# A change to a kernel

A Trainium2 kernel in raw Bass. Each change is traced through the code before it is run; then its result is given, and at the end why.

## The inputs

The reference program's inputs, by name, type and shape:

~~~text
x: float32 [16, 100, 512]
ctx_2048: float32 [16, 361, 512]
mask_1xSxS2_ff0: float32 [1, 100, 361]
L0_attn_w_q: float32 [512, 512]
L0_attn_w_k: float32 [512, 512]
L0_attn_w_v: float32 [512, 512]
L0_attn_w_o: float32 [512, 512]
L0_xattn_Wq: float32 [512, 2048]
L0_xattn_bq: float32 [2048]
L0_xattn_Wk: float32 [512, 512]
L0_xattn_bk: float32 [512]
L0_xattn_Wv: float32 [512, 512]
L0_xattn_bv: float32 [512]
L0_xattn_Wo: float32 [2048, 512]
L0_xattn_qn_w: float32 [128]
L0_xattn_kn_w: float32 [128]
L0_ffn_router_w: float32 [512, 8]
L0_ffn_router_b: float32 [8]
L0_ffn_expert_w: float32 [8, 512, 512]
L0_ffn_expert_b: float32 [8, 512]
L0_ffn_proj_w: float32 [512, 512]
L0_ffn_proj_b: float32 [512]
L0_ffn_norm_w: float32 [512]
~~~

## The kernel

This version passes the check below. Parts that the changes do not touch are left out, as marked.

~~~python
from contextlib import ExitStack
import concourse.bass as bass
from concourse import mybir
F32 = mybir.dt.float32
F32R = mybir.dt.float32r
U32 = mybir.dt.uint32
BF16 = mybir.dt.bfloat16
I32 = mybir.dt.int32
ALU = mybir.AluOpType
ACT = mybir.ActivationFunctionType
AX = mybir.AxisListType
P = 128
B, S, D = 16, 100, 512
DC = D // P
# ... lines 15 to 19 left out
XH, XKV, XHD = 16, 4, 128
XG = XH // XKV
SE = 361
KC, KT = 3, 121
SEP = KC * KT
SEQ = SE + 1
# ... lines 26 to 31 stand in the diff
def wait(eng, sem, value):
    if not isinstance(value, int) or value > 0:
        eng.wait_ge(sem, value)
def product3(eng, out, lhi, llo, rhi, rlo, terms, first=True, last=True):
# ... lines 36 to 38 left out
    for c in terms:
        for l, r in ((lhi, rhi), (lhi, rlo), (llo, rhi)):
            mm = eng.matmul(out, lhsT=l(c), rhs=r(c), start=first and k == 0, stop=last and k == n - 1)
            k += 1
    return mm
def self_attention_phase(nc, sem, x_nat, xT, w_q, w_k, w_v, w_o, Wq, bq, qn_w, kn_w, causal, ident, x1_d, q_d):
    with ExitStack() as ctx:
        def sb(name, shape, dt=F32):
            return ctx.enter_context(nc.sbuf_tensor(name, shape, dt))
# ... lines 48 to 57 left out
        stage = sb("a_stage", [P, 2, DC, D])
# ... lines 59 to 79 left out
        junk = sb("a_junk", [S, XG * XHD])
# ... lines 81 to 85 left out
        consts, w_raw, w_hi, w_lo = sem("a_consts"), [sem("a_w_raw0"), sem("a_w_raw1")], sem("a_w_hi"), sem("a_w_lo")
# ... lines 87 to 93 left out
        pt_done, pt_ev, v_done, v_ev = sem("pt_done"), sem("pt_ev"), sem("v_done"), sem("v_ev")
# ... lines 95 to 101 left out
        pieces = [(w_v, wvh[:], wvl[:]), (w_o, woh[:], wol[:])]
# ... lines 103 to 257 left out
        def _(act):
            def split_hi(n):
                act.wait_ge(w_raw[n % 2], 16 * (n // 2 + 1))
                act.activation(pieces[n][1], stage[:, n % 2], ACT.Copy).then_inc(w_hi, 1)
# ... lines 262 to 322 left out
        def _(dve):
            def split_lo(n):
                dve.wait_ge(w_hi, n + 1)
                dve.tensor_tensor(pieces[n][2], stage[:, n % 2], pieces[n][1].bitcast(F32),
                                  ALU.subtract).then_inc(w_lo, 1)
# ... lines 328 to 369 left out
            def body(i, par, pair):
# ... lines 371 to 413 left out
                if front:
                    dve.wait_ge(oT_hi, i + 1)
                    dve.tensor_tensor(oTl[:].rearrange("p c t -> p (c t)"), bank[7][:, 0:DC * S],
                                      oTh[:].bitcast(F32).rearrange("p c t -> p (c t)"),
                                      ALU.subtract).then_inc(oT_lo, 1)
# ... lines 419 to 421 left out
                if front:
# ... lines 423 to 430 left out
                    wait(dve, x1_out, 16 * i)
# ... lines 432 to 444 left out
        def _(pool):
# ... lines 446 to 452 left out
            def body(i, par, pair):
# ... lines 454 to 471 left out
                if front:
                    pool.wait_ge(mv_set, i + 1)
                    pool.tensor_tensor(rstd[:], mv[:, 1:2], ln_eps_s[0:S, :], ALU.add).then_inc(rstd_set, 1)
# ... lines 475 to 484 stand in the diff
        bv_s = sb("b_bv", [P, XKV])
        half_s = sb("b_half", [P, XG])
        rms_eps_s = sb("b_rms_eps", [P, XG])
# ... lines 488 to 503 stand in the diff
        pTh, pTl = sb("b_pTh", [KT, KC, XG * S], F32R), sb("b_pTl", [KT, KC, XG * S], F32R)
        oTh, oTl = sb("b_oTh", [P, XKV, XG * S], F32R), sb("b_oTl", [P, XKV, XG * S], F32R)
        x1_s, y_s = sb("b_x1", [S, D]), sb("b_y", [S, D])
        stat, mv, rstd = sb("b_stat", [S, 6]), sb("b_mv", [S, 2]), sb("b_rstd", [S, 1])
        bank = [ctx.enter_context(nc.psum_tensor(f"b_bank{k}", [P, 512], F32)) for k in range(8)]
        s_bank, t_bank, o_bank, kv_bank, y_bank = bank[0:2], bank[2:4], bank[4], bank[5:7], bank[7]
        consts, set_up = sem("b_consts"), sem("b_set_up")
        w_raw, w_hi, w_lo = [sem("b_w_raw0"), sem("b_w_raw1")], sem("b_w_hi"), sem("b_w_lo")
# ... lines 512 to 516 left out
        v_done, v_hi, v_lo = sem("b_v_done"), sem("b_v_hi"), sem("b_v_lo")
        k_done, k_ev, k_ss, k_rs, k_rdy = sem("k_done"), sem("k_ev"), sem("k_ss"), sem("k_rs"), sem("k_rdy")
        kt_done, kt_hi, kt_lo = sem("kt_done"), sem("kt_hi"), sem("kt_lo")
        y_done, ysum, stat_set, mv_set = sem("b_y_done"), sem("b_ysum"), sem("b_stat_set"), sem("b_mv_set")
        rstd_set, x2_rdy, x1_in, x2_out = sem("b_rstd_set"), sem("x2_rdy"), sem("x1_in"), sem("x2_out")
# ... lines 522 to 527 stand in the diff
        logits_s, rank_s, cst = router_logits(stage), router_ranks(stage), route_consts(stage)
        pieces = []
        for w, h, l, n in ((Wk, Wkh, Wkl, DC), (Wv, Wvh, Wvl, DC), (Wo, Woh, Wol, XH)):
            pieces += [(w[:, c:c + 2], h[:, c:c + 2], l[:, c:c + 2]) for c in range(0, n, 2)]
# ... lines 532 to 554 left out
        def _(sp):
            def load_ctx(jn, c):
                if c == 0:
                    wait(sp, ctx_lo, 3 * jn)
                if c == 2:
                    sp.wait_ge(ctx_lo, 3 * jn + 1)
                src = ctxT[bass.ds(KC * jn + c, 1)].rearrange("a p c t -> p (a c) t")
                sp.dma_start(ctxr[:, c % 2], src).then_inc(ctx_in[c % 2], 16)
            def load_q(n, slot, free):
                wait(sp, s_done, free)
                src = q_d[bass.ds(n, 1)].rearrange("a p h t -> p (a h) t")
                sp.dma_start(q_s[:, slot].bitcast(F32), src).then_inc(q_in[slot], 16)
            def load_weights(n):
                if n >= 2:
                    sp.wait_ge(w_lo, n - 1)
                sp.dma_start(stage[:, n % 2], pieces[n][0]).then_inc(w_raw[n % 2], 16)
# ... lines 571 to 573 left out
            sp.dma_start(bk_s[:], bk.partition_broadcast(KT)).then_inc(consts, 16)
            sp.dma_start(ident_s[:], ident).then_inc(consts, 16)
            load_ctx(0, 1)
            load_q(0, 0, 0)
            sp.dma_start(mask_s[:], mask).then_inc(consts, 16)
            sp.dma_start(bv_s[:], bv).then_inc(consts, 16)
# ... lines 580 to 582 left out
            def body(j, par):
                first, last, past = kinds(j)
                if not past:
# ... lines 586 to 589 left out
                    if not last:
# ... lines 591 to 593 left out
                    if first:
                        load_weights(KV_PIECES + 2)
# ... lines 596 to 601 stand in the diff
                        load_weights(KV_PIECES + 5)
                    wait(sp, ysum, j)
                    sp.dma_start(x1_s[:], x1_d[bass.ds(j, 1)].rearrange("a t d -> t (a d)")).then_inc(x1_in, 16)
                if not past and not last:
                    load_q(4 * j + 4, 0, 16 * j + 12)
                if not first:
                    sp.wait_ge(x2_rdy, j)
                    sp.dma_start(x2_d[bass.ds(j - 1, 1)].rearrange("a t d -> t (a d)"), y_s[:]).then_inc(x2_out, 16)
                if first:
                    load_weights(KV_PIECES + 6)
                    load_weights(KV_PIECES + 7)
                    sp.wait_ge(w_lo, len(pieces))
                    sp.dma_start(rw_s, router_w).then_inc(router_in, 16)
                    sp.dma_start(rb_s, router_b.partition_broadcast(S)).then_inc(router_in, 16)
                    sp.dma_start(cst, route_c).then_inc(router_in, 16)
            over_batches(sp, body)
        @block.tensor
        def _(pe):
            def scores(j, s, h, par):
# ... lines 621 to 624 left out
                wait(pe, t_rdy, 16 * j + 4 * s + h - 1)
# ... lines 626 to 629 left out
            def transpose_probs(n, s, c):
                if c == 0:
                    pe.wait_ge(p_rdy, 4 * n + 4)
                    wait(pe, pt_lo, 3 * n)
# ... lines 634 to 639 left out
            def values_product(n, kv, j):
# ... lines 641 to 643 left out
                wait(pe, o_lo, n)
                cols = slice(kv * XHD, (kv + 1) * XHD)
                product3(pe, o_bank[:, 0:XG * S], lambda c: Vh[:, c, cols], lambda c: Vl[:, c, cols],
                         lambda c: pTh[:, c, :], lambda c: pTl[:, c, :], range(KC)).then_inc(o_done, 1)
            def values(j, c):
                if c == 2 and not (isinstance(j, int) and j == 0):
                    pe.wait_ge(v_lo, 3 * j + 1)
                product3(pe, value_bank(j, c)[0:KT, :], lambda i: ctxh[:, c, i, :], lambda i: ctxl[:, c, i, :],
                         lambda i: Wvh[:, i, :], lambda i: Wvl[:, i, :], range(DC)).then_inc(v_done, 1)
            def keys(jn, c, chunks=range(DC)):
                if chunks[0] == 0:
                    pe.wait_ge(ctx_lo, 3 * jn + c + 1)
                    if c < 2:
                        wait(pe, v_lo, 3 * (jn - 1) + c + 2)
# ... lines 658 to 672 left out
            def output(j, kv, heads=range(XG)):
                if heads[0] == 0:
                    pe.wait_ge(o_lo, 4 * j + kv + 1)
                if kv == 0 and heads[0] == 0:
                    wait(pe, ysum, j)
                mm = product3(pe, y_bank[0:S, :], lambda h: oTh[:, kv, h * S:(h + 1) * S],
                              lambda h: oTl[:, kv, h * S:(h + 1) * S], lambda h: Woh[:, XG * kv + h, :],
                              lambda h: Wol[:, XG * kv + h, :], heads, first=kv == 0 and heads[0] == 0,
                              last=kv == XKV - 1 and heads[-1] == XG - 1)
# ... lines 682 to 704 left out
            def body(j, par):
                first, last, past = kinds(j)
                for s in range(1 if past else 4):
# ... lines 708 to 733 left out
                    if s >= 2 and first:
                        pe.wait_ge(w_lo, KV_PIECES + 2 * (s - 1))
# ... lines 736 to 755 left out
                elif first:
                    pe.wait_ge(w_lo, len(pieces))
            over_batches(pe, body)
        @block.scalar
        def _(act):
            def split_hi(n):
                act.wait_ge(w_raw[n % 2], 16 * (n // 2 + 1))
                act.activation(pieces[n][1], stage[:, n % 2], ACT.Copy).then_inc(w_hi, 1)
            def keys_hi(jn, c, par):
                act.wait_ge(kt_done, 3 * jn + c + 1)
                act.activation(kTh[:, par, :, c * KT:(c + 1) * KT],
                               kv_bank[KEY_T_BANK[c]][:, 0:XKV * KT].rearrange("d (k t) -> d k t", k=XKV),
                               ACT.Copy).then_inc(kt_hi, 1)
            def values_hi(j, c):
                act.wait_ge(v_done, 3 * j + c + 1)
                act.activation(Vh[:, c, :], value_bank(j, c)[0:KT, :], ACT.Copy).then_inc(v_hi, 1)
            def probs_hi(n, c):
                act.wait_ge(pt_done, 3 * n + c + 1)
                act.activation(pTh[:, c, :], t_bank[c % 2][0:KT, 0:XG * S], ACT.Copy).then_inc(pt_hi, 1)
# ... lines 775 to 779 left out
            def x2_transposed(b):
                act.wait_ge(rt_done, b + 1)
                wait(act, lg_done, b)
# ... lines 783 to 788 stand in the diff
            for c in range(KC):
                values_hi(0, c)
                keys_hi(0, c, 0)
            def body(j, par):
                first, last, past = kinds(j)
                for s in range(1 if past else 4):
# ... lines 795 to 803 left out
                        exponent(j, s, 3)
# ... lines 805 to 810 stand in the diff
                        act.activation(oTh[:, kv, :], o_bank[:, 0:XG * S], ACT.Identity,
                                       bias=bv_s[:, kv:kv + 1]).then_inc(o_hi, 1)
                    if s == 0 and now and not first:
                        for c in range(KC):
                            values_hi(j, c)
                    if s in (2, 3) and not last:
                        keys_hi(j + 1, s - 2, 1 - par)
                    if s == 3 and not last:
# ... lines 819 to 823 left out
        def _(dve):
            def split_lo(n):
                dve.wait_ge(w_hi, n + 1)
                dve.tensor_tensor(pieces[n][2], stage[:, n % 2], pieces[n][1].bitcast(F32),
                                  ALU.subtract).then_inc(w_lo, 1)
            def key_squares(jn, c):
# ... lines 830 to 832 left out
                dve.tensor_tensor(kn[:, c % 2, :], key_bank(jn, c)[0:KT, :], bk_s[:], ALU.add).then_inc(k_ev, 1)
                wait(dve, k_ss, 3 * jn + c)
# ... lines 835 to 846 left out
            def keys_lo(jn, c, par):
                dve.wait_ge(kt_hi, 3 * jn + c + 1)
                cols = slice(c * KT, (c + 1) * KT)
                dve.tensor_tensor(kTl[:, par, :, cols],
                                  kv_bank[KEY_T_BANK[c]][:, 0:XKV * KT].rearrange("d (k t) -> d k t", k=XKV),
                                  kTh[:, par, :, cols].bitcast(F32), ALU.subtract).then_inc(kt_lo, 1)
            def values_lo(j, c):
                dve.wait_ge(v_hi, 3 * j + c + 1)
                dve.tensor_tensor(Vl[:, c, :], value_bank(j, c)[0:KT, :], Vh[:, c, :].bitcast(F32),
                                  ALU.subtract).then_inc(v_lo, 1)
            def probs_lo(n, c):
                dve.wait_ge(pt_hi, 3 * n + c + 1)
                dve.tensor_tensor(pTl[:, c, :], t_bank[c % 2][0:KT, 0:XG * S], pTh[:, c, :].bitcast(F32),
                                  ALU.subtract).then_inc(pt_lo, 1)
# ... lines 861 to 870 left out
            dve.memset(rms_eps_s[:], XHD * RMS_EPS).then_inc(set_up, 1)
            dve.memset(ln_eps_s[:], LN_EPS).then_inc(set_up, 1)
            dve.memset(probs[:, :, :, SE:SEP], 0.0).then_inc(set_up, 1)
# ... lines 874 to 890 left out
            def body(j, par):
                first, last, past = kinds(j)
                for s in range(1 if past else 4):
# ... lines 894 to 924 left out
                    if before:
                        kv = (s + 3) % 4
                        dve.wait_ge(o_hi, n)
                        dve.scalar_tensor_tensor(out=oTl[:, kv, :], in0=o_bank[:, 0:XG * S], scalar=bv_s[:, kv:kv + 1],
                                                 in1=oTh[:, kv, :].bitcast(F32), op0=ALU.add,
                                                 op1=ALU.subtract).then_inc(o_lo, 1)
# ... lines 931 to 933 left out
                    if s == 3 and not last:
                        keys_lo(j + 1, 1, 1 - par)
                        keys_lo(j + 1, 2, 1 - par)
# ... lines 937 to 949 stand in the diff
                    add_up(late, B - 1, B, 4)
# ... lines 951 to 958 left out
            def add_up(tmp, b0, b1, before):
# ... lines 960 to 967 left out
                dve.tensor_reduce(rank_s[:, b0:b1], above, AX.X, ALU.add).then_inc(rank_set, 1)
# ... lines 969 to 984 left out
            def apply_norm(j):
                dve.wait_ge(rstd_set, 2 * (j + 1))
                dve.tensor_scalar(y_s[:], y_s[:], mv[:, 0:1], rstd[:, 0:1], ALU.subtract,
                                  ALU.mult).then_inc(x2_rdy, 1)
            over_batches(dve, body)
        @block.gpsimd
        def _(pool):
            def carry_wait(k):
                pool.tensor_tensor(pcarry[:, k:k + 1], half_s[:, 0:1], half_s[:, 0:1], ALU.add)
            def split_ctx(jn, c):
                pool.wait_ge(ctx_in[c % 2], ctx_loads(jn, c))
                wait(pool, v_done, 3 * (jn - 1) + c + 1)
                carry_wait(c)
                pool.tensor_scalar(ctxh[:, c], ctxr[:, c % 2], 1.0, 1.0, ALU.mult, ALU.mult).then_inc(ctx_hi, 1)
                pool.wait_ge(ctx_hi, 3 * jn + c + 1)
                pool.tensor_tensor(ctxl[:, c], ctxr[:, c % 2], ctxh[:, c].bitcast(F32),
                                   ALU.subtract).then_inc(ctx_lo, 1)
            def key_rsqrt(jn, c):
                k = 3 * jn + c
                pool.wait_ge(k_ss, k + 1)
                pool.tensor_tensor(krs[:, c, :], kss[:, c, :], rms_eps_s[0:KT, :], ALU.add).then_inc(k_rs, 1)
                pool.wait_ge(k_rs, 2 * k + 1)
                pool.tensor_tensor(krs[:, c, :], krs[:, c, :], half_s[0:KT, :], ALU.pow).then_inc(k_rs, 1)
# ... lines 1008 to 1018 left out
            for c in range(KC):
                key_rsqrt(0, c)
            def body(j, par):
                first, last, past = kinds(j)
                if not past:
                    normalise(j, 0)
                    if not last:
                        split_ctx(j + 1, 0)
                        split_ctx(j + 1, 1)
                    normalise(j, 1)
                    if not last:
# ... lines 1030 to 1035 stand in the diff
                    pool.wait_ge(mv_set, j)
                    pool.tensor_tensor(rstd[:], mv[:, 1:2], ln_eps_s[0:S, :], ALU.add).then_inc(rstd_set, 1)
                    pool.wait_ge(rstd_set, 2 * j - 1)
                    pool.tensor_tensor(rstd[:], rstd[:], half_s[0:S, 0:1], ALU.pow).then_inc(rstd_set, 1)
                if not past:
# ... lines 1041 to 1048 stand in the diff
    return stage[0:S, 1, 0, P:P + B * E].rearrange("p (b e) -> p b e", e=E)
def route_consts(stage):
# ... lines 1051 to 1063 stand in the diff
        half_s = small[:, 0:1]
        ss, rr, rstd = [[small[:, 4 + k * NT + t:5 + k * NT + t] for t in range(NT)] for k in range(3)]
        mv = [small[:, 4 + 3 * NT + 2 * t:6 + 3 * NT + 2 * t] for t in range(NT)]
        shift = [small[:, 4 + 5 * NT + t:5 + 5 * NT + t] for t in range(NT)]
        stat = sb("c_stat", [P, NT, 6])
        nw_s, pb_s, ones_s = stage[:, 0, 0], stage[0:1, 0, 1], stage[:, 1, 0, 0:P]
        x2a = sb("c_x2a", [P, 3, D])
        xg = sb("c_xg", [P, 3, D])
        tok_s, tok_f = sb("c_tok", [P, NJ], U32), sb("c_tok_f", [P, NJ])
        pick_b, pick_s = sb("c_pick_b", [S, B, 4], U32), sb("c_pick", [P, NT, 4], U32)
        te_s, te_f = sb("c_te", [1, NJ], I32), sb("c_te_f", [1, NJ])
        logit, rank = router_logits(stage), router_ranks(stage)
        with ExitStack() as early:
            def rt(name, shape):
                return early.enter_context(nc.sbuf_tensor(name, shape, F32))
# ... lines 1079 to 1087 left out
        eb_s = sb("c_eb", [P, E, D])
        with nc.sbuf_tensor("c_cmp", [S, 2 * B, NT - 1], F32) as cmp_s, nc.sbuf_tensor("c_te_cmp", [1, NJ, E], F32) as te_cmp, \
                nc.sbuf_tensor("c_ntile", [S, E, NT], F32) as ntile:
            pass
        xgh, xgl = sb("c_xgh", [P, 2, DC, P], F32R), sb("c_xgl", [P, 2, DC, P], F32R)
        with nc.sbuf_tensor("c_Z", [S, 2 * B, 2, NJ], BF16) as Zs, nc.sbuf_tensor("c_by_pick", [S, 3, 2, B, E], F32) as by_pick:
            pass
        h_s, y_s = sb("c_h", [P, 2, D]), sb("c_y", [P, 2, D])
        with nc.sbuf_tensor("c_Q", [S, 2 * B, P], BF16) as Qs, nc.sbuf_tensor("c_Zone", [S, 2 * B, NJ], BF16) as Zone:
            pass
# ... lines 1098 to 1117 stand in the diff
        x2_in, eb_in = [sem(f"c_x2_in{k}") for k in range(5)], sem("c_eb_in")
        ident_in, set_up, pick_out, pick_in = sem("c_ident_in"), sem("c_set_up"), sem("c_pick_out"), sem("c_pick_in")
        w_raw, w_hi, w_lo = [sem(f"c_w_raw{k}") for k in range(18)], sem("c_w_hi"), [sem("c_w_lo_pool"), sem("c_w_lo_dve")]
# ... lines 1121 to 1125 left out
        r_in, r_w1, c_rdy = [sem(f"c_r_in{k}") for k in range(NT)], sem("c_r_w1"), sem("c_c_rdy")
        ct_done, c_hi, c_lo, p_done = sem("c_ct_done"), sem("c_c_hi"), sem("c_c_lo"), sem("c_p_done")
        tail_in, pb_split = sem("c_tail_in"), sem("c_pb_split")
# ... lines 1129 to 1139 stand in the diff
        def weight_of(t, k):
            return pick_s[0:rows(t), t, 2 + k:3 + k].bitcast(F32)
        def x2_tile(t):
            return x2a[0:rows(t), t] if t < 3 else x2b[0:rows(t), t - 3]
# ... lines 1144 to 1155 stand in the diff
            sp.wait_ge(pick_rdy, 2)
            sp.dma_start(pick_d.rearrange("(b s) c -> s b c", s=S), pick_b[:]).then_inc(pick_out, 16)
            sp.dma_start(pb_s, proj_b.rearrange("(a d) -> a d", a=1)).then_inc(tail_in, 16)
            sp.dma_start(nw_s, norm_w.partition_broadcast(P)).then_inc(tail_in, 16)
            sp.dma_start(x2a[:], x2_f[0:3 * P, :].rearrange("(t p) d -> p t d", p=P)).then_inc(x2_in[0], 16)
            sp.wait_ge(pick_out, 16)
            full = (NT - 1) * P
            sp.dma_start(pick_s[:, 0:NT - 1], pick_d[0:full, :].rearrange("(t p) c -> p t c", p=P)).then_inc(pick_in, 16)
            sp.dma_start(pick_s[0:rows(NT - 1), NT - 1], pick_d[full:B * S, :]).then_inc(pick_in, 16)
            for j in range(NJ):
                sp.wait_ge(y_rdy, j + 1)
                sp.dma_start(y_d[j * P:(j + 1) * P, :], y_s[:, j % 2]).then_inc(y_out[j % 2], 16)
            sp.wait_ge(r_w1, 1)
            for k in range(3):
                sp.dma_start(x2b[:, 3 * k:3 * k + 3], x2_f[(3 + 3 * k) * P:(6 + 3 * k) * P, :].rearrange("(t p) d -> p t d", p=P)).then_inc(x2_in[k + 1], 16)
            sp.dma_start(x2b[0:rows(NT - 1), NT - 4], x2_f[(NT - 1) * P:B * S, :]).then_inc(x2_in[4], 16)
            for t in range(NT):
                sp.wait_ge(o_rdy, t + 1)
                sp.dma_start(out_f[t * P:t * P + rows(t), :], u_s[0:rows(t), t]).then_inc(out_in, 16)
            sp.wait_ge(out_in, 16 * NT)
        @block.tensor
        def _(pe):
# ... lines 1178 to 1199 left out
            for j in range(NJ):
                e = e_next
                if j + 1 < NJ:
# ... lines 1203 to 1211 stand in the diff
                    w = [Ehl[:, bass.ds(e, 1), k, c, :].rearrange("p a d -> p (a d)") for k in range(2)]
                    pe.matmul(h_bank[j % 2][:], lhsT=xgh[:, j % 2, c, :], rhs=w[0], start=c == 0, stop=False)
# ... lines 1214 to 1216 left out
            def transpose_combined(t):
                pe.wait_ge(c_rdy, t + 1)
                n = rows(t)
                for c in range(DC):
                    mm = pe.transpose(t_bank[t % 2][:, c * P:c * P + n], r_s[0:n, 0, t, c * P:(c + 1) * P], ident_s[0:n, 0:n])
# ... lines 1222 to 1228 stand in the diff
                    transpose_combined(t + 1)
                pe.wait_ge(c_lo, t + 1)
                wait(pe, u_rdy, t - 1)
                n = rows(t)
                product3(pe, p_bank[t % 2][0:n, :], lambda c: cTh[:, t % 2, c, 0:n], lambda c: cTl[:, t % 2, c, 0:n],
                         lambda c: Phl[:, 0, c, :], lambda c: Phl[:, 1, c, :], range(DC), last=False)
# ... lines 1235 to 1237 left out
        def _(act):
            def split_hi(n):
                act.wait_ge(w_raw[n], 16)
                act.activation(pieces[n][2], pieces[n][1], ACT.Copy).then_inc(w_hi, 1)
# ... lines 1242 to 1248 stand in the diff
                wait(act, h_done, j - 1)
                act.activation(xgh[:, j % 2].rearrange("p c t -> p (c t)"), t_bank[j % 2][:], ACT.Copy).then_inc(g_hi, 1)
            slots_hi(0)
            for j in range(NJ):
                if j + 1 < NJ:
                    slots_hi(j + 1)
# ... lines 1255 to 1263 stand in the diff
                    act.wait_ge(tail_in, 32)
                    act.activation(ones_r[:], ones_s[0:1, :], ACT.Copy).then_inc(pb_split, 1)
                    act.activation(pbh[:], pb_s, ACT.Copy).then_inc(pb_split, 1)
            def weigh_first(t):
                n = rows(t)
                act.wait_ge(r_in[t], 32)
                act.activation(r_s[0:n, 0, t], r_s[0:n, 0, t], ACT.Copy, scale=weight_of(t, 0)).then_inc(r_w1, 1)
            def combined_hi(t):
                n = rows(t)
                act.wait_ge(ct_done, t + 1)
                wait(act, p_done, t - 1)
                act.activation(cTh[:, t % 2, :, 0:n], t_bank[t % 2][:].rearrange("p (c t) -> p c t", c=DC)[:, :, 0:n],
                               ACT.Copy).then_inc(c_hi, 1)
            def square(t):
                n = rows(t)
                act.wait_ge(u_rdy, t + 1)
                act.activation(junk[0:n, t % 2], u_s[0:n, t], ACT.Square, accum_out=ss[t][0:n, :]).then_inc(sq_done, 1)
            def layer_norm(t):
                n = rows(t)
                act.wait_ge(shift_set, t + 1)
                act.activation(u_s[0:n, t], u_s[0:n, t], ACT.Identity, scale=rstd[t][0:n, :], bias=shift[t][0:n, :]).then_inc(o_rdy, 1)
# ... lines 1285 to 1295 left out
        def _(dve):
# ... lines 1297 to 1300 left out
            dve.wait_ge(rank_set, 2)
# ... lines 1302 to 1305 left out
            dve.tensor_tensor(chosen[:, 1], picked[:], chosen[:, 0], ALU.subtract).then_inc(route, 1)
            dve.wait_ge(route, 3)
            dve.tensor_tensor(dlogit[:], logit, over_experts(lmax[:]), ALU.subtract).then_inc(route, 1)
# ... lines 1309 to 1316 left out
            count = run[0][:, 8 + B - 1]
# ... lines 1318 to 1337 left out
            dve.tensor_tensor(cmp_s[:], q12.unsqueeze(2).to_broadcast([S, 2 * B, NT - 1]),
                              thr_s[:, 1:NT].unsqueeze(1).to_broadcast([S, 2 * B, NT - 1]), ALU.is_ge).then_inc(route, 1)
# ... lines 1340 to 1363 left out
            dve.wait_ge(route, 30)
# ... lines 1365 to 1378 stand in the diff
            dve.tensor_reduce(wsum[:], weight[:], AX.X, ALU.add).then_inc(route, 1)
# ... lines 1380 to 1389 left out
                                     op1=ALU.add).then_inc(pick_rdy, 1)
# ... lines 1391 to 1402 stand in the diff
                dve.wait_ge(h_done, j + 1)
                wait(dve, y_rdy, j - 1)
                dve.tensor_tensor(h_s[:, j % 2], h_bank[j % 2][:], eb_s[:, bass.ds(e, 1), :].rearrange("p a d -> p (a d)"),
                                  ALU.add).then_inc(h_rdy, 1)
            def combine(t):
                n = rows(t)
                dve.wait_ge(r_w1, t + 1)
                dve.scalar_tensor_tensor(out=r_s[0:n, 0, t], in0=r_s[0:n, 1, t], scalar=weight_of(t, 1), in1=r_s[0:n, 0, t],
                                         op0=ALU.mult, op1=ALU.add).then_inc(c_rdy, 1)
            def combined_lo(t):
                n = rows(t)
                dve.wait_ge(c_hi, t + 1)
                dve.tensor_tensor(cTl[:, t % 2, :, 0:n], t_bank[t % 2][:].rearrange("p (c t) -> p c t", c=DC)[:, :, 0:n],
                                  cTh[:, t % 2, :, 0:n].bitcast(F32), ALU.subtract).then_inc(c_lo, 1)
            def residual(t):
# ... lines 1418 to 1421 left out
                dve.tensor_tensor(u_s[0:n, t], p_bank[t % 2][0:n, :], x2_tile(t), ALU.add).then_inc(u_rdy, 1)
            def mean_square(t):
                n = rows(t)
                dve.wait_ge(sq_done, t + 1)
                dve.tensor_scalar(rr[t][0:n, :], ss[t][0:n, :], D * RMS_EPS, None, ALU.add).then_inc(ms_set, 1)
# ... lines 1427 to 1447 left out
            dve.tensor_tensor(pbl[:], pb_s, pbh[:].bitcast(F32), ALU.subtract).then_inc(pb_split, 1)
            dve.tensor_scalar(nw_s, nw_s, float(D) ** 0.5, None, ALU.mult).then_inc(pb_split, 1)
            dve.wait_ge(pb_split, 4)
            combine(0)
            for t in range(NT + 3):
                if t + 1 < NT:
                    combine(t + 1)
                if t < NT:
                    combined_lo(t)
                if 2 <= t <= NT + 1:
                    mean_square(t - 2)
                if 1 <= t <= NT:
# ... lines 1460 to 1462 left out
                if 2 <= t <= NT + 1:
                    rms_norm(t - 2)
# ... lines 1465 to 1471 stand in the diff
                pool.indirect_dma_start(out=xg[:, j % 3], out_offset=None, in_=x2_f,
# ... lines 1473 to 1478 left out
            pool.wait_ge(x2_out, 16 * B)
# ... lines 1480 to 1487 stand in the diff
                n = rows(t)
                for k in range(2):
                    pool.indirect_dma_start(out=r_s[0:n, k, t], out_offset=None, in_=y_d,
# ... lines 1491 to 1513 left out
def build(nc, args, out):
    x1_d = nc.dram_tensor("x1_d", (B, S, D), F32, kind="Internal").ap()
    x2_d = nc.dram_tensor("x2_d", (B, S, D), F32, kind="Internal").ap()
    y_d = nc.dram_tensor("y_d", (NJ * P, D), F32, kind="Internal").ap()
    pick_d = nc.dram_tensor("pick_d", (B * S, 4), U32, kind="Internal").ap()
    q_d = nc.dram_tensor("q_d", (B * XKV, P, 2, XG * S), F32, kind="Internal").ap()
    first = []
    def early_sem(name):
        first.append(nc.alloc_semaphore(name=name))
        return first[-1]
    with ExitStack() as ctx:
        def sem(name):
# ... lines 1526 to 1540 stand in the diff
    def chunks(w):
        return w.reshape(w.shape[0] // P, P, w.shape[1]).transpose(1, 0, 2)
    a = {k: np.asarray(v) for k, v in inputs.items()}
    x, context = a["x"], a["ctx_2048"]
    padded = np.zeros((B, SEP, D), context.dtype)
    padded[:, :SE] = context
    token = np.arange(B)[None, :] * S + np.arange(P)[:, None]
    route_c = np.concatenate([
# ... lines 1549 to 1595 left out
~~~

## The check

Each version is built for the chip and then run in the instruction-level simulator with its race detector on. The run must end, and the outputs must be finite and agree with the reference within bounds. A version can fail by a data race, a semaphore race, a deadlock, NaN or inf, wrong values, a read of memory that it has not written, or a refusal by the build. The simulator fills memory that was never written with NaN and refuses most reads of bytes that still belong to an earlier tile. The race detector takes semaphore waits and drains, with what follows from them, as order. Queue order serves between TensorE's matmuls and transposes, except in the row-tile case below; on another engine it does not order a compute instruction's write after an earlier compute instruction's read, whatever the distance. It also counts as data races, when nothing orders them, two engines on one PSUM bank and 32-partition quadrant, reads included; two matmuls from different row tiles of one tiling mode into one bank and quadrant; and two Pool instructions in which different Q7 cores both read or both write the same 16 partitions, the cores being counted from each operand's start partition. A wait on an engine's compute instruction covers its earlier compute instructions. Most reads of SBUF or PSUM bytes last written under another tensor's name are refused, padding included.

## Change 1, to the kernel above

~~~diff
--- before.py
+++ after.py
@@ -26,6 +26,7 @@
 E = 8
 NT = 13
 NJ = 32
+PRE = 3
 ROUTE_WIDTHS = (S, P, NJ, E * E, NT, B)
 ROUTE_COLS = sum(ROUTE_WIDTHS)
 ROUTE_SPANS = [(sum(ROUTE_WIDTHS[:k]), sum(ROUTE_WIDTHS[:k + 1])) for k in range(len(ROUTE_WIDTHS))]
@@ -475,10 +476,17 @@
                     pool.wait_ge(rstd_set, 2 * i + 1)
                     pool.tensor_tensor(rstd[:], rstd[:], half_s[0:S, 0:1], ALU.pow).then_inc(rstd_set, 1)
             over_batches(pool, body)
-def cross_attention_phase(nc, sem, stage, ctxT, Wk, Wv, Wo, bk, bv, mask, ident, router_w, router_b, route_c, x1_d, q_d, x2_d):
+def cross_attention_phase(nc, sem, stage, ctxT, Wk, Wv, Wo, bk, bv, mask, ident, router_w, router_b, route_c, expert_w, Ehl, x1_d, q_d, x2_d):
     with ExitStack() as ctx:
         def sb(name, shape, dt=F32):
             return ctx.enter_context(nc.sbuf_tensor(name, shape, dt))
+        first_pieces = expert_alias(nc, expert_w, Ehl, PRE, "b")
+        Wkh, Wkl = sb("b_Wkh", [P, DC, D], F32R), sb("b_Wkl", [P, DC, D], F32R)
+        Wvh, Wvl = sb("b_Wvh", [P, DC, D], F32R), sb("b_Wvl", [P, DC, D], F32R)
+        ctxr = sb("b_ctxr", [P, 2, DC, KT])
+        ctxh, ctxl = sb("b_ctxh", [P, KC, DC, KT], F32R), sb("b_ctxl", [P, KC, DC, KT], F32R)
+        junk = sb("b_junk", [KT, XKV * XHD])
+        kn = sb("b_kn", [KT, 2, XKV * XHD])
         ident_s = sb("b_ident", [P, P])
         mask_s = sb("b_mask", [S, SE])
         bk_s = sb("b_bk", [KT, XKV * XHD])
@@ -488,16 +496,15 @@
         ln_eps_s = sb("b_ln_eps", [P, 1])
         carry = sb("b_carry", [S, XG + 1])
         pcarry = sb("b_pcarry", [P, 16])
-        Wkh, Wkl = sb("b_Wkh", [P, DC, D], F32R), sb("b_Wkl", [P, DC, D], F32R)
-        Wvh, Wvl = sb("b_Wvh", [P, DC, D], F32R), sb("b_Wvl", [P, DC, D], F32R)
         Woh, Wol = sb("b_Woh", [P, XH, D], F32R), sb("b_Wol", [P, XH, D], F32R)
         q_s = sb("b_q", [P, 2, 2, XG * S], F32R)
-        ctxr = sb("b_ctxr", [P, 2, DC, KT])
-        ctxh, ctxl = sb("b_ctxh", [P, KC, DC, KT], F32R), sb("b_ctxl", [P, KC, DC, KT], F32R)
-        kn = sb("b_kn", [KT, 2, XKV * XHD])
-        junk = sb("b_junk", [KT, XKV * XHD])
         kss, krs = sb("b_kss", [KT, KC, XKV]), sb("b_krs", [KT, KC, XKV])
-        kTh, kTl = sb("b_kTh", [P, 2, XKV, SEP + 1], F32R), sb("b_kTl", [P, 2, XKV, SEP + 1], F32R)
+        with nc.sbuf_tensor("b_equal", [S, (B - 1) * E * E], F32) as equal_s:
+            pass
+        kTh = sb("b_kTh", [P, 2, XKV, SEP + 1], F32R)
+        with nc.sbuf_tensor("b_above", [S, (B - 1) * E * E], F32) as above_s:
+            pass
+        kTl = sb("b_kTl", [P, 2, XKV, SEP + 1], F32R)
         Vh, Vl = sb("b_Vh", [KT, KC, XKV * XHD], F32R), sb("b_Vl", [KT, KC, XKV * XHD], F32R)
         probs = sb("b_probs", [S, 2, XG, SEP])
         nmax, psums, rinv = sb("b_nmax", [S, 2, XG]), sb("b_psums", [S, 2, XG]), sb("b_rinv", [S, 2, XG])
@@ -522,6 +529,7 @@
         router_in, rt_done, rt_ev, lg_done, lg_ev = [sem(f"b_{k}") for k in ("router_in", "rt_done", "rt_ev", "lg_done", "lg_ev")]
         rk, rank_set = sem("b_rk"), sem("b_rank_set")
         tri_s = route_const(stage, 3)
+        e_raw, e_hi, e_lo = [sem(f"b_e_raw{n}") for n in range(2 * PRE)], sem("b_e_hi"), sem("b_e_lo")
         rw_s = stage[:, 0, 0, 0:DC * E].rearrange("p (c e) -> p c e", e=E)
         rb_s = stage[0:S, 0, 0, DC * E:(DC + 1) * E]
         x2T = stage[:, 0, 1, 0:DC * S]
@@ -596,6 +604,11 @@
                         load_weights(KV_PIECES + 3)
                     if not last:
                         load_ctx(j + 1, 2)
+                    if last:
+                        sp.wait_ge(v_done, KC * B)
+                        for n in range(2 * PRE):
+                            raw = first_pieces[n][1].rearrange("p (c d) -> p c d", c=2)
+                            sp.dma_start(raw, first_pieces[n][0]).then_inc(e_raw[n], 16)
                     load_q(4 * j + 3, 1, 16 * j + 8)
                     if first:
                         load_weights(KV_PIECES + 4)
@@ -783,6 +796,9 @@
                 if isinstance(b, int) and b == 0:
                     act.wait_ge(w_lo, len(pieces))
                 act.activation(x2T, kv_bank[0][:, 0:DC * S], ACT.Copy).then_inc(rt_ev, 1)
+            def expert_hi(n):
+                act.wait_ge(e_raw[n], 16)
+                act.activation(first_pieces[n][2], first_pieces[n][1], ACT.Copy).then_inc(e_hi, 1)
             for n in range(KV_PIECES):
                 split_hi(n)
             act.wait_ge(consts, 64)
@@ -805,6 +821,9 @@
                     if first:
                         for k in range(2):
                             split_hi(KV_PIECES + 2 * s + k)
+                    if last and s >= 2:
+                        for m in range(PRE * (s - 2), PRE * (s - 1)):
+                            expert_hi(m)
                     if before:
                         kv = (s + 3) % 4
                         act.wait_ge(o_done, n)
@@ -937,13 +956,12 @@
                     if s == 3 and not first:
                         dve.wait_ge(x2_out, 16 * j)
                 if past:
-                    early = [a.rearrange(f)[0:S, 0:(B - 1) * E * E] for a, f in
-                             ((ctxr[:], "p k c t -> p (k c t)"), (kn[:], "t k d -> t (k d)"))]
-                    late = [junk[0:S, k * E * E:(k + 1) * E * E] for k in range(2)]
+                    early = [equal_s[:], above_s[:]]
+                    late = [kn[0:S, 0, k * E * E:(k + 1) * E * E] for k in range(2)]
                     compare(early, 0, B - 1)
                     residual_norm(j - 1)
+                    apply_norm(j - 1)
                     add_up(early, 0, B - 1, 0)
-                    apply_norm(j - 1)
                     keep_logits(B - 1)
                     dve.wait_ge(lg_ev, B)
                     compare(late, B - 1, B)
@@ -1030,6 +1048,9 @@
                         key_rsqrt(j + 1, 0)
                         split_ctx(j + 1, 2)
                     normalise(j, 2)
+                    if last:
+                        expert_lo(0)
+                        expert_lo(1)
                     if not last:
                         key_rsqrt(j + 1, 1)
                 if not first:
@@ -1041,8 +1062,26 @@
                     if not last:
                         key_rsqrt(j + 1, 2)
                     normalise(j, 3)
+                    if last:
+                        for n in range(2, 2 * PRE):
+                            expert_lo(n)
+            def expert_lo(n):
+                pool.wait_ge(e_hi, n + 1)
+                pool.tensor_tensor(first_pieces[n][3], first_pieces[n][1], first_pieces[n][2].bitcast(F32),
+                                   ALU.subtract).then_inc(e_lo, 1)
             over_batches(pool, body)
     return rank_set, x2_out
+def expert_alias(nc, expert_w, split, count, phase):
+    pieces = []
+    with ExitStack() as raw:
+        low = []
+        for e in range(count):
+            raw.enter_context(nc.sbuf_tensor(f"{phase}_Eskip{e}", [P, DC, D], F32))
+            low.append(raw.enter_context(nc.sbuf_tensor(f"{phase}_Eraw{e}", [P, DC, D], F32)))
+    return [split_piece(expert_w[e], low[e], split[:, e], k) for e in range(count) for k in range(2)]
+def split_piece(src, raw, hl, k):
+    half = slice(2 * k, 2 * k + 2)
+    return [src[:, half]] + [a[:, half].rearrange("p c d -> p (c d)") for a in (raw, hl[:, 0], hl[:, 1])]
 def router_logits(stage):
     return stage[0:S, 1, 1, D - B * E:D].rearrange("p (b e) -> p b e", e=E)
 def router_ranks(stage):
@@ -1051,13 +1090,23 @@
     return stage[:, 1, 1, 0:ROUTE_COLS]
 def route_const(stage, k):
     return route_consts(stage)[0:S, ROUTE_SPANS[k][0]:ROUTE_SPANS[k][1]]
-def feed_forward_phase(nc, sem, stage, rank_set, x2_out, x2_d, y_d, pick_d, expert_w, expert_b, proj_w, proj_b, norm_w,
+def feed_forward_phase(nc, sem, stage, rank_set, x2_out, x2_d, y_d, pick_d, expert_w, Ehl, expert_b, proj_w, proj_b, norm_w,
                        ident, out):
     x2_f = x2_d.rearrange("b s d -> (b s) d")
     out_f = out.rearrange("b s d -> (b s) d")
     with ExitStack() as ctx:
         def sb(name, shape, dt=F32):
             return ctx.enter_context(nc.sbuf_tensor(name, shape, dt))
+        with ExitStack() as tail:
+            def tl(name, shape, dt=F32):
+                return tail.enter_context(nc.sbuf_tensor(name, shape, dt))
+            r_s = tl("c_r", [P, 2, NT, D])
+            x2b = tl("c_x2b", [P, NT - 3, D])
+            u_s = tl("c_u", [P, NT, D])
+            junk = tl("c_junk", [P, 2, D])
+            cTh, cTl = tl("c_cTh", [P, 2, DC, P], F32R), tl("c_cTl", [P, 2, DC, P], F32R)
+        pieces = expert_alias(nc, expert_w, Ehl, E, "c")
+        sb("c_Eall", [P, E, 2, DC, D])
         ident_s = sb("c_ident", [P, P])
         below_s, iota_s, slot_s, tri_s, thr_s, tokid_s = [route_const(stage, k) for k in range(len(ROUTE_SPANS))]
         small = sb("c_small", [P, 7 * NT + 4])
@@ -1098,20 +1147,6 @@
         with nc.sbuf_tensor("c_Pskip", [P, DC, D], F32), nc.sbuf_tensor("c_Praw", [P, DC, D], F32) as Praw:
             pass
         Phl = sb("c_Phl", [P, 2, DC, D], F32R)
-        with ExitStack() as tail:
-            def tl(name, shape, dt=F32):
-                return tail.enter_context(nc.sbuf_tensor(name, shape, dt))
-            r_s = tl("c_r", [P, 2, NT, D])
-            x2b = tl("c_x2b", [P, NT - 3, D])
-            u_s = tl("c_u", [P, NT, D])
-            junk = tl("c_junk", [P, 2, D])
-            cTh, cTl = tl("c_cTh", [P, 2, DC, P], F32R), tl("c_cTl", [P, 2, DC, P], F32R)
-        with ExitStack() as raw:
-            Eraw = []
-            for e in range(E):
-                raw.enter_context(nc.sbuf_tensor(f"c_Eskip{e}", [P, DC, D], F32))
-                Eraw.append(raw.enter_context(nc.sbuf_tensor(f"c_Eraw{e}", [P, DC, D], F32)))
-        Ehl = sb("c_Ehl", [P, E, 2, DC, D], F32R)
         bank = [ctx.enter_context(nc.psum_tensor(f"c_bank{k}", [P, 512], F32)) for k in range(8)]
         t_bank, h_bank, p_bank = bank[0:2], bank[2:4], bank[2:4]
         in_bank, all_bank, tok_bank = bank[5:8]
@@ -1129,11 +1164,7 @@
         ms_set, var_set, shift_set = sem("c_ms_set"), sem("c_var_set"), sem("c_shift_set")
         u_rdy, sq_done, rr_set, norm_step = sem("c_u_rdy"), sem("c_sq_done"), sem("c_rr_set"), sem("c_norm_step")
         mv_set, rstd_set, o_rdy, out_in = sem("c_mv_set"), sem("c_rstd_set"), sem("c_o_rdy"), sem("c_out_in")
-        def piece(src, raw, hl, k):
-            half = slice(2 * k, 2 * k + 2)
-            return [src[:, half]] + [a[:, half].rearrange("p c d -> p (c d)") for a in (raw, hl[:, 0], hl[:, 1])]
-        pieces = [piece(expert_w[e], Eraw[e], Ehl[:, e], k) for e in range(E) for k in range(2)]
-        pieces += [piece(proj_w, Praw, Phl, k) for k in range(2)]
+        pieces += [split_piece(proj_w, Praw, Phl, k) for k in range(2)]
         NP = len(pieces)
         def rows(t):
             return P if t < NT - 1 else B * S - P * (NT - 1)
@@ -1144,12 +1175,12 @@
         block = ctx.enter_context(nc.Block())
         @block.sync
         def _(sp):
-            for n in range(NP):
-                if n == 4:
+            for n in range(2 * PRE, NP):
+                if n == 2 * PRE + 4:
                     sp.dma_start(ident_s[:], ident).then_inc(ident_in, 16)
                     sp.dma_start(eb_s[:], expert_b.partition_broadcast(P)).then_inc(eb_in, 16)
+                if n == 2 * E:
                     sp.wait_ge(xg_in[1], 16)
-                if n == 2 * E - 2:
                     sp.wait_ge(x2_out, 16 * B)
                 raw = pieces[n][1].rearrange("p (c d) -> p c d", c=2)
                 sp.dma_start(raw, pieces[n][0]).then_inc(w_raw[n], 16)
@@ -1203,9 +1234,9 @@
                     transpose_slots(j + 1)
                 pe.wait_ge(g_lo, j + 1)
                 wait(pe, h_rdy, j - 1)
-                if j < E:
-                    wait(pe, w_lo[0], j)
-                    pe.wait_ge(w_lo[1], j + 2)
+                if PRE <= j < E:
+                    pe.wait_ge(w_lo[0], j - PRE + 1)
+                    pe.wait_ge(w_lo[1], j - PRE + 1)
                 for c in range(DC):
                     if c == DC - 1 and j + 1 < NJ:
                         e_next = expert(j + 1)
@@ -1222,7 +1253,7 @@
                 mm.then_inc(ct_done, 1)
             pe.wait_ge(h_rdy, NJ)
             pe.wait_ge(pb_split, 3)
-            pe.wait_ge(w_lo[0], E + 1)
+            pe.wait_ge(w_lo[0], E - PRE + 2)
             transpose_combined(0)
             for t in range(NT):
                 if t + 1 < NT:
@@ -1242,7 +1273,7 @@
             act.activation(iota_b[:], iota_s, ACT.Copy).then_inc(iota_set, 1)
             act.wait_ge(route, 5)
             act.activation(elogit[:], dlogit[:], ACT.Exp).then_inc(exp_rdy, 1)
-            for n in range(4):
+            for n in range(2 * PRE, 2 * E):
                 split_hi(n)
             def slots_hi(j):
                 act.wait_ge(gt_done, j + 1)
@@ -1255,9 +1286,6 @@
                 act.wait_ge(h_rdy, j + 1)
                 wait(act, y_out[j % 2], 16 * (j // 2))
                 act.activation(y_s[:, j % 2], h_s[:, j % 2], ACT.Silu).then_inc(y_rdy, 1)
-                if 2 * j + 4 < 2 * E:
-                    split_hi(2 * j + 4)
-                    split_hi(2 * j + 5)
                 if j == E - 1:
                     split_hi(2 * E)
                     split_hi(2 * E + 1)
@@ -1365,14 +1393,13 @@
             dve.scalar_tensor_tensor(out=tok_s[:], in0=tok_f[:], scalar=float(S), in1=tok_bank[:, 0:NJ], op0=ALU.mult,
                                      op1=ALU.add).then_inc(tok_set, 1)
             def split_lo(n):
-                dve.wait_ge(w_hi, n + 1)
+                dve.wait_ge(w_hi, n + 1 - 2 * PRE)
                 dve.tensor_tensor(pieces[n][3], pieces[n][1], pieces[n][2].bitcast(F32), ALU.subtract).then_inc(w_lo[1], 1)
             def slots_lo(j):
                 dve.wait_ge(g_hi, j + 1)
                 dve.tensor_tensor(xgl[:, j % 2].rearrange("p c t -> p (c t)"), t_bank[j % 2][:],
                                   xgh[:, j % 2].bitcast(F32).rearrange("p c t -> p (c t)"), ALU.subtract).then_inc(g_lo, 1)
-            split_lo(0)
-            split_lo(1)
+            split_lo(2 * PRE + 1)
             dve.wait_ge(exp_rdy, 1)
             dve.tensor_tensor(weight[:], picked[:], elogit[:], ALU.mult).then_inc(route, 1)
             dve.wait_ge(route, 31)
@@ -1391,12 +1418,12 @@
             dve.wait_ge(route, 36)
             dve.tensor_copy(pick_b[:].bitcast(F32)[:, :, 2:4].rearrange("p b k -> p k b"),
                             w12.rearrange("p (k b) -> p k b", k=2)).then_inc(pick_rdy, 1)
-            split_lo(3)
+            split_lo(2 * PRE + 3)
             slots_lo(0)
             dve.wait_ge(eb_in, 16)
             for j in range(NJ):
-                if 1 <= j <= E - 2:
-                    split_lo(2 * j + 3)
+                if j < E - PRE - 2:
+                    split_lo(2 * (PRE + j) + 5)
                 if j + 1 < NJ:
                     slots_lo(j + 1)
                 e = dve.value_load(te_s[0:1, j:j + 1], min_val=0, max_val=E - 1)
@@ -1465,7 +1492,7 @@
         @block.gpsimd
         def _(pool):
             def split_lo(n):
-                pool.wait_ge(w_hi, n + 1)
+                pool.wait_ge(w_hi, n + 1 - 2 * PRE)
                 pool.tensor_tensor(pieces[n][3], pieces[n][1], pieces[n][2].bitcast(F32), ALU.subtract).then_inc(w_lo[0], 1)
             def gather_slots(j):
                 wait(pool, gt_done, j - 2)
@@ -1480,8 +1507,11 @@
             pool.wait_ge(tok_set, 1)
             for j in range(NJ):
                 gather_slots(j)
-                if 2 <= j <= E:
-                    split_lo(2 * (j - 1))
+                if j == 2:
+                    split_lo(2 * PRE)
+                    split_lo(2 * PRE + 2)
+                if PRE <= j < E - 2:
+                    split_lo(2 * j + 4)
                 if j in (E + 2, E + 3):
                     split_lo(2 * E + j - E - 2)
             def gather_results(t):
@@ -1526,15 +1556,17 @@
             return ctx.enter_context(nc.semaphore(name))
         a = args
         stage = ctx.enter_context(nc.sbuf_tensor("stage", [P, 2, 2, D], F32))
+        with nc.sbuf_tensor("Esplit", [P, E, 2, DC, D], F32R) as Ehl:
+            pass
         self_attention_phase(nc, early_sem, a["x"], a["xT"], a["w_q"], a["w_k"], a["w_v"], a["w_o"], a["Wq"], a["bq"],
                              a["qn_w"], a["kn_w"], a["causal"], a["ident"], x1_d, q_d)
         numbers = sorted(handle.num for handle in first)
         nc.gpsimd.sem_clear(range(numbers[0], numbers[-1] + 1))
         rank_set, x2_out = cross_attention_phase(nc, sem, stage, a["ctxT"], a["Wk"], a["Wv"], a["Wo"], a["bk"], a["bv"],
-                                                  a["mask"], a["ident"], a["router_w"], a["router_b"], a["route_c"], x1_d, q_d, x2_d)
+                                                  a["mask"], a["ident"], a["router_w"], a["router_b"], a["route_c"], a["expert_w"], Ehl, x1_d, q_d, x2_d)
         for handle in first:
             nc.release_semaphore(handle)
-        feed_forward_phase(nc, sem, stage, rank_set, x2_out, x2_d, y_d, pick_d, a["expert_w"], a["expert_b"], a["proj_w"],
+        feed_forward_phase(nc, sem, stage, rank_set, x2_out, x2_d, y_d, pick_d, a["expert_w"], Ehl, a["expert_b"], a["proj_w"],
                            a["proj_b"], a["norm_w"], a["ident"], out)
 def layouts(inputs):
     import numpy as np
~~~

### Trace

1. The hunks in order.
 - PRE = 3.
 - Phase b takes `expert_w` and `Ehl`. It reorders its SBUF tensors, adds `first_pieces`, and puts placeholders `b_equal` and `b_above` at the starts of kTh and kTl.
 - New semaphores: six `e_raw`, `e_hi`, `e_lo`.
 - sp loads six raw pieces in the last batch.
 - ACT gets `expert_hi`, three pieces at s = 2 and three at s = 3.
 - DVE's router temporaries move from ctxr/kn/junk to b_equal/b_above/kn, and `apply_norm` goes before `add_up`.
 - Pool gets `expert_lo`.
 - `expert_alias` and `split_piece` become functions.
 - Phase c's tail, raw and Ehl region moves to the front, held by `c_Eall`.
 - sp, PE, ACT, DVE and Pool in phase c start at piece 6.
 - `build` makes `Esplit`.

2. Addresses, bytes per partition. `stage` takes 0 to 8192. `Esplit` is 8·2·4·512·4 = 131072, so 8192 to 139264. Expert e has its high part at 8192+16384e and its low part 8192 above. `expert_alias` alternates Eskip and Eraw of 8192 each from the same base, so Eraw_e equals the low half: 16384, 32768, 49152. The last early piece ends at 57344.

3. Which phase b tensors lie there? Wkh, Wkl, Wvh, Wvl fill 8192 to 40960. ctxr (3872) ends at 44832, ctxh (5808) at 50640, ctxl at about 56460, junk (2048) at about 58530, kn (4096) at about 62620. The raw and high writes therefore hit the K and V weights, the context and about the first 860 bytes of junk, but not kn.

4. Are those all dead when the DMAs start? `sp.wait_ge(v_done, KC * B)` asks for 48, and three increments per batch for 16 batches make exactly 48. `values(15, c)` is the last reader of Wv, ctxh and ctxl. `keys(15, c)` belongs to batch 14's body and precedes it on the TensorE queue. Pool's ctxr reads end before `ctx_lo`, which `keys` waits for. The K/V weight splits end before PE first uses them. The junk writes for key squares precede k_ss, then krs, k_rdy and the transposes whose kt_done `keys_hi` consumes. PE's exact order is in left-out lines, but the printed `keys_hi(j + 1, ...)` calls sit in the body before. No fault appears here.

5. Does anything still write that range later? The old `late` used junk and the old `early[0]` used ctxr. Both are moved: `late` is kn[0:S, 0, 0:128], above 57344, and `early` is the placeholders. So Pool's low parts are not overwritten in the router tail.

6. b_equal and b_above are 15·64·4 = 3840 bytes. One parity of kTh is 4·364·4 = 5824 bytes, so only parity 0 is covered. Batch 15 has parity 1, and parity 0 last held batch 14, whose scores PE finished before batch 15's. DVE has consumed batch 15's scores before it enters the `past` body. The bytes are written as b_equal/b_above and read back by DVE under those names. No kTh read of parity 0 follows.

7. Does `apply_norm(j - 1)` before `add_up` lose an order? It waits rstd_set ≥ 32, which Pool reaches from mv_set ≥ 16 in its own past body. Pool needs nothing from `add_up`. `add_up` uses early and rank_s, apart from y_s. Its inner waits are left out, but the order of rk increments does not change, since `apply_norm` increments only x2_rdy.

8. Names and hazards for a piece. The DMA writes b_Eraw. ACT waits e_raw[n] ≥ 16, reads b_Eraw and writes Esplit high. Pool waits e_hi ≥ n+1, reads both and writes Esplit low over the raw bytes element for element. Both reads find their own name. Pool operands are SBUF, F32 in and F32R out, all starting at partition 0. The overwritten high region is ordered too, since e_raw follows from v_done = 48.

9. Deadlock in phase b? sp waits v_done before `load_q(4j+3)`. PE's `values(15)` belongs to s = 0 and needs only earlier q loads. ACT issues `expert_hi(0..2)` directly after `exponent(15, 2, 3)`. Pool reaches `expert_lo(0)` after `normalise(15, 2)`, which already needs that exponent. ACT's expert_hi needs only sp. Pool's rstd for batch 14 now waits behind e_hi = 2, but nothing printed on the way to e_hi = 2 needs that rstd. s = 3 has pieces 3 to 5, and Pool takes 2 to 5 after `normalise(15, 3)`. No cycle appears.

10. Phase c reads among experts 0 to 2 at j = 0, 1, 2 with no `w_lo` wait, and `e_lo` has no waiter. Is Pool ordered before PE? The phases are separate `Block`s. The code before the change already let phase c's sp write raw pieces and ident over phase b tensors with no wait, and let Pool clear phase a's semaphores after its block. Both need a completing barrier at a block's end. `expert_lo(5)` is a Pool instruction inside that block, so the same join covers it. This leans on the builder's block exit, which is not printed.

11. Phase c counts. ACT runs pieces 6 to 15 in order, then 16 and 17, so w_hi for piece n is n−5, equal to `n + 1 - 2 * PRE`. DVE: 7, 9, then 11, 13, 15 at j = 0, 1, 2. Pool: 6, 8 at j = 2, then 10, 12, 14 at j = 3, 4, 5, then 16, 17 at j = 10, 11. Each piece is done once. PE at j = 3 needs (1, 1), pieces 6 and 7. At j = 5 it needs (3, 3), pieces 10 and 11. At j = 7 it needs (5, 5), pieces 14 and 15. The final wait is 8−3+2 = 7, Pool's full seven.

12. Does Pool get stuck? Piece 10 follows gather_slots(3), which waits gt_done ≥ 1, and piece 14 follows gather_slots(5), which waits gt_done ≥ 3. PE reaches both transposes before its waits at j = 5 and 7. DVE's split_lo(7) precedes the exp_rdy wait, and ACT's Exp precedes split_hi(6). ACT now does ten splits before slots_hi(0), and sp loads pieces up to 15 with no wait, so they arrive.

13. `sp.wait_ge(xg_in[1], 16)` moved from piece 4 to piece 16. Could pieces 10 to 15 hit routing temporaries? Eraw3 to Eraw7 lie below 139264, and every routing tensor now lies above `c_Eall`. Praw may overlap routing temporaries, but it is still loaded after that wait. x2_out is still waited for before x2a's load. ident and eb are again issued after four pieces, at n = 10.

14. The tail: r_s 53248, x2b 20480, u_s 26624, junk 4096, cTh and cTl 4096 each sum to 112640, below 131072. They sit over Ehl as before, and x2b waits r_w1, which follows the expert tiles. SBUF totals barely change. Eight more semaphores join phases b and c, a count that cannot be formed in full.

15. Weighing: no race, name clash, count error or cycle was found. The riskiest access is PE's read of experts 0 to 2, closed by the block's end. For the early DMAs over live phase b tensors, `sp.wait_ge(v_done, KC * B)` closes the hazard. The remaining doubt is in left-out lines of PE and `add_up`. The forecast is a pass.

Verdict before the run: it passes the check (chance of passing: 83 in 100).

### Result

The version passed the check. It also gave the right result on a Trainium2 chip.

## Why change 1 passed

A near version read memory that it had not written, or went out of bounds:

~~~text
RuntimeError: Attempt to read data for sbuf tensor c_Ehl (id: 123) accessed memory that's potentially conflicting with
  - b_Esplit (line 1081, 
~~~

From that version to this one:

~~~diff
--- before.py
+++ after.py
@@ -477,9 +477,9 @@
                     pool.tensor_tensor(rstd[:], rstd[:], half_s[0:S, 0:1], ALU.pow).then_inc(rstd_set, 1)
             over_batches(pool, body)
-def cross_attention_phase(nc, sem, stage, ctxT, Wk, Wv, Wo, bk, bv, mask, ident, router_w, router_b, route_c, expert_w, x1_d, q_d, x2_d):
+def cross_attention_phase(nc, sem, stage, ctxT, Wk, Wv, Wo, bk, bv, mask, ident, router_w, router_b, route_c, expert_w, Ehl, x1_d, q_d, x2_d):
     with ExitStack() as ctx:
         def sb(name, shape, dt=F32):
             return ctx.enter_context(nc.sbuf_tensor(name, shape, dt))
-        first_pieces = expert_alias(nc, expert_w, PRE, "b")
+        first_pieces = expert_alias(nc, expert_w, Ehl, PRE, "b")
         Wkh, Wkl = sb("b_Wkh", [P, DC, D], F32R), sb("b_Wkl", [P, DC, D], F32R)
         Wvh, Wvl = sb("b_Wvh", [P, DC, D], F32R), sb("b_Wvl", [P, DC, D], F32R)
@@ -1072,5 +1072,5 @@
             over_batches(pool, body)
     return rank_set, x2_out
-def expert_alias(nc, expert_w, count, phase):
+def expert_alias(nc, expert_w, split, count, phase):
     pieces = []
     with ExitStack() as raw:
@@ -1079,7 +1079,5 @@
             raw.enter_context(nc.sbuf_tensor(f"{phase}_Eskip{e}", [P, DC, D], F32))
             low.append(raw.enter_context(nc.sbuf_tensor(f"{phase}_Eraw{e}", [P, DC, D], F32)))
-    with nc.sbuf_tensor(f"{phase}_Esplit", [P, count, 2, DC, D], F32R) as Ehl:
-        pass
-    return [split_piece(expert_w[e], low[e], Ehl[:, e], k) for e in range(count) for k in range(2)]
+    return [split_piece(expert_w[e], low[e], split[:, e], k) for e in range(count) for k in range(2)]
 def split_piece(src, raw, hl, k):
     half = slice(2 * k, 2 * k + 2)
@@ -1093,5 +1091,5 @@
 def route_const(stage, k):
     return route_consts(stage)[0:S, ROUTE_SPANS[k][0]:ROUTE_SPANS[k][1]]
-def feed_forward_phase(nc, sem, stage, rank_set, x2_out, x2_d, y_d, pick_d, expert_w, expert_b, proj_w, proj_b, norm_w,
+def feed_forward_phase(nc, sem, stage, rank_set, x2_out, x2_d, y_d, pick_d, expert_w, Ehl, expert_b, proj_w, proj_b, norm_w,
                        ident, out):
     x2_f = x2_d.rearrange("b s d -> (b s) d")
@@ -1108,6 +1106,6 @@
             junk = tl("c_junk", [P, 2, D])
             cTh, cTl = tl("c_cTh", [P, 2, DC, P], F32R), tl("c_cTl", [P, 2, DC, P], F32R)
-        pieces = expert_alias(nc, expert_w, E, "c")
-        Ehl = sb("c_Ehl", [P, E, 2, DC, D], F32R)
+        pieces = expert_alias(nc, expert_w, Ehl, E, "c")
+        sb("c_Eall", [P, E, 2, DC, D])
         ident_s = sb("c_ident", [P, P])
         below_s, iota_s, slot_s, tri_s, thr_s, tokid_s = [route_const(stage, k) for k in range(len(ROUTE_SPANS))]
@@ -1559,4 +1557,6 @@
         a = args
         stage = ctx.enter_context(nc.sbuf_tensor("stage", [P, 2, 2, D], F32))
+        with nc.sbuf_tensor("Esplit", [P, E, 2, DC, D], F32R) as Ehl:
+            pass
         self_attention_phase(nc, early_sem, a["x"], a["xT"], a["w_q"], a["w_k"], a["w_v"], a["w_o"], a["Wq"], a["bq"],
                              a["qn_w"], a["kn_w"], a["causal"], a["ident"], x1_d, q_d)
@@ -1564,8 +1564,8 @@
         nc.gpsimd.sem_clear(range(numbers[0], numbers[-1] + 1))
         rank_set, x2_out = cross_attention_phase(nc, sem, stage, a["ctxT"], a["Wk"], a["Wv"], a["Wo"], a["bk"], a["bv"],
-                                                  a["mask"], a["ident"], a["router_w"], a["router_b"], a["route_c"], a["expert_w"], x1_d, q_d, x2_d)
+                                                  a["mask"], a["ident"], a["router_w"], a["router_b"], a["route_c"], a["expert_w"], Ehl, x1_d, q_d, x2_d)
         for handle in first:
             nc.release_semaphore(handle)
-        feed_forward_phase(nc, sem, stage, rank_set, x2_out, x2_d, y_d, pick_d, a["expert_w"], a["expert_b"], a["proj_w"],
+        feed_forward_phase(nc, sem, stage, rank_set, x2_out, x2_d, y_d, pick_d, a["expert_w"], Ehl, a["expert_b"], a["proj_w"],
                            a["proj_b"], a["norm_w"], a["ident"], out)
 def layouts(inputs):
~~~

The change keeps the split weights of experts 0 to 2 across the phase boundary. Phase b writes their high and low parts through `first_pieces`. Phase c makes no copy, and PE reads them through `Ehl[:, bass.ds(e, 1), k, c, :]`.

The easiest place to break is the name. The check refuses most reads of bytes last written under another tensor's name.

The near version wrote them as `{phase}_Esplit`, so `b_Esplit`, and phase c read `c_Ehl`. The message names that pair: "Attempt to read data for sbuf tensor c_Ehl" conflicts with "b_Esplit". The addresses agreed; only the name differed. PE's weight read is the likely reader.

Here `build` makes one tensor, `nc.sbuf_tensor("Esplit", [P, E, 2, DC, D], F32R) as Ehl`, and hands it to both phases. `sb("c_Eall", ...)` only reserves the space and is never accessed in the printed lines. The raw pieces keep one name within each phase.

The data hazards are held by `sp.wait_ge(v_done, KC * B)`, which is 48, before DMAs over the K/V weights and context. In phase c's expert loop PE waits on `w_lo` only for `PRE <= j < E` (the wait for `E - PRE + 2` comes after the loop), so experts 0 to 2 have no `w_lo` wait of their own; the end of phase b's block orders them. No printed line shows that block's exit.

The trace in hindsight. The forecast was right. Steps 2 to 4 and 11 carried most of it: the addresses, v_done = 48 and the recounted piece numbers hold. The trace only partly reached the deciding risk. Step 8 checks names inside phase b, and step 10 asks about order but not under which name phase c reads experts 0 to 2.

Step 13 is false in "every routing tensor now lies above `c_Eall`": `logit, rank = router_logits(stage), router_ranks(stage)` and the route constants lie in `stage`, at 0 to 8192. Its conclusion stands, since raw pieces start at 16384.

Steps 4, 6, 7 and 9 lean partly on left-out PE, ACT and DVE lines, and step 10 on the unprinted block exit. The result settles these doubts for the check.

To carry over. When a change prepares data in one phase for a later phase at the same SBUF address, check that writer and reader use the same tensor name as well as the same bytes, and that a wait or the phase's end orders them. Before loading early, check that the last readers of the old contents are waited for.
